# A change to a kernel

A Trainium2 kernel in raw Bass. Each change is traced through the code before it is run; then its result is given, and at the end why.

## The inputs

The reference program's inputs, by name, type and shape:

~~~text
x: float32 [16, 256, 320]
ctx_2048: float32 [16, 256, 512]
fside_S_0: float32 [256]
L0_xattn_Wq: float32 [320, 320]
L0_xattn_Wk: float32 [512, 320]
L0_xattn_Wv: float32 [512, 320]
L0_xattn_Wk_ip: float32 [512, 320]
L0_xattn_Wv_ip: float32 [512, 320]
L0_xattn_Wout: float32 [320, 320]
L0_xattn_bout: float32 [320]
L1_xattn_W_q: float32 [320, 320]
L1_xattn_W_k: float32 [512, 320]
L1_xattn_W_v: float32 [512, 320]
L1_xattn_W_k_ip: float32 [512, 320]
L1_xattn_W_v_ip: float32 [512, 320]
L1_xattn_W_out: float32 [320, 320]
L1_xattn_b_out: float32 [320]
~~~

## The kernel

This version passes the check below. Parts that the changes do not touch are left out, as marked.

~~~python
from contextlib import ExitStack
import concourse.bass as bass
from concourse import mybir
F32 = mybir.dt.float32
F32R = mybir.dt.float32r
I32 = mybir.dt.int32
ALU = mybir.AluOpType
ACT = mybir.ActivationFunctionType
AX = mybir.AxisListType
B, S, C, CD, H, D = 16, 256, 320, 512, 20, 16
T = 256
HG = 4
NGRP = H // HG
SLOT = 32
CK, CC = 112, (0, 112, 208)
TWICE = 3 * CK - C
CO, TWICE_O = (0, 112, 209), 3 * CK - C - 1
MT = [(0, 112), (112, 112), (224, 96)]
OF_GROUP = ((0,), (0, 1), (1,), (1, 2), (2,))
KC = CD // 128
Q_PARTS = (0, 1, 0)
K_PARTS = (0, 0, 1)
KQ, KM = 65, 65
STACKS = 2 * len(Q_PARTS)
LEAD, ROWS = 11, 2
SCALE = float(D) ** -0.5
EPS = 1e-12
ROOT_STEPS, ROOT_SEED = 12, float(0x5f3759df)
NP = 8
S1, G1 = B * H, B * NGRP
T0, T1 = -2 * H, 2 * S1 + 4 * H
NT0, NI0, NV0, TRK0 = 77, T - 77, D + 1, KM + 4
NT, NI, NV, TRK1 = T - 4, 4, D + 6, KM + 2
N2 = NT - 128
NIP = B * NI
NS, NZ = 4, 6
# ... lines 37 to 49 left out
NORM, ONCE = -9, -6
ROOTS = tuple(range(2 * H, 2 * H + 32, 4))
FILL0, WV0, WO0 = 4 - H, (-7 - H, -3 - H), -8
WQ_IN, WQ_HI, WQ_LO = S1 - 39, S1 - 35, S1 - 34
WK_IN, WK_HI, WK_LO = S1 - 38, S1 - 33, S1 - 32
WV_IN, WV_HI, WV_LO = S1 - 28, S1 - 24, S1 - 23
WO_IN, WO_HI, WO_LO = S1 + 35, S1 + 41, (S1 + 43, S1 + 46, S1 + 49)
MASKS_IN, SMALL = S1 - 21, S1 - 19
ONES_OF = (S1 - 18, S1 + 2)
def of0(t, off):
    b, r = divmod(t - off, H)
    return b + 1 if r == 0 and 0 <= b + 1 < B else None
def of1(t, off):
    return of0(t - S1, off)
def at0(t, name, *at):
    for b in range(B):
        off = LATE0.get(b, AT0).get(name, AT0[name])
        for n in at:
            off = off[n]
        if t == off + H * (b - 1):
            return b
    return None
def slot1(b, name, *at):
    off = LATE1.get(b, AT1).get(name, AT1[name])
    for n in at:
        off = off[n]
    return off
def at1(t, name, *at):
    for b in range(B):
        if t - S1 == slot1(b, name, *at) + H * (b - 1):
            return b
    return None
def both(t, off0, off1):
    return fore(of0(t, off0), of1(t, off1))
def fore(b0, b1):
    return [b for b in (b0, None if b1 is None else B + b1) if b is not None]
def due_group(t, off, lo=0, hi=2 * G1):
    g, r = divmod(t - off, HG)
    return g if r == 0 and lo <= g < hi else None
def stacked(b):
    return 16 * STACKS * b + (16 if b > B else 0)
def mrows(g):
    return 16 * (g // 2 + 1)
class Ring:
    def __init__(self, banks):
        self.banks, self.freed, self.until, self.bank = banks, [None] * len(banks), [T0] * len(banks), {}
    def take(self, key, freed, until, among):
        n = min(range(among), key=lambda i: self.until[i])
        free, self.freed[n], self.until[n] = self.freed[n], freed, until
        self.bank[key] = self.banks[n]
        return self.bank[key], free
def product(e, out, pairs):
    for n, (lhs, rhs) in enumerate(pairs):
        ins = e.matmul(out, lhs, rhs, start=(n == 0), stop=(n == len(pairs) - 1))
    return ins
def product3(e, out, lhs, rhs, cut_l, cut_r, chunks):
    return product(e, out, [(cut_l(lhs[i], c), cut_r(rhs[j], c)) for c in range(chunks) for i, j in ((0, 0), (1, 0), (0, 1))])
def semaphores(nc, ctx, names):
    return {n: ctx.enter_context(nc.semaphore("s_" + n)) for n in names.split()}
def whole(w_dr):
    return w_dr.rearrange("(k p) n -> p k n", p=128)
def build(nc, ctx, a, parts_h, sel_h, rows_h, vall, x1, x1_t, out):
    def tiles(stack):
        def sb(name, shape, dt=F32):
            return stack.enter_context(nc.sbuf_tensor(name, shape, dt))
        def pair(name, shape):
            return sb(name + "H", shape, F32R), sb(name + "L", shape, F32R)
        return sb, pair
    with ExitStack() as raw:
        sb, _ = tiles(raw)
        WQR, WKR, WVR, WOR = ([sb(f"{n}R{i}", [128, k, C]) for i in range(2)] for n, k in (("WQ", 3), ("WK", KC), ("WV", KC), ("WO", 3)))
    sb, pair = tiles(ctx)
    WQ, WK, WV, WO = pair("WQ", [128, 3, C]), pair("WK", [128, KC, C]), pair("WV", [128, KC, C]), pair("WO", [128, 3, C])
    IDENT, MASK, HALF = sb("IDENT", [128, 128]), sb("MASK", [128, 2]), sb("HALF", [128, NIP])
    XT, XTS = sb("XT", [128, 3, S]), pair("XTS", [128, 3, S])
    CT, CTS = sb("CT", [128, KC, T]), pair("CTS", [128, KC, T])
    QKF, PARTS = sb("QKF", [128, 3, 2 * S]), sb("PARTS", [128, 3, 2, 2 * S], F32R)
    QS, KS = sb("QS", [TRK0, H, S], F32R), sb("KS", [TRK0, H, T], F32R)
    MX, MN, NH = sb("MX", [128, 2, 2, 2 * HG]), sb("MN", [128, 2, 2, 4 * HG], F32R), sb("NH", [128, 2, 8 * HG])
    P, PVS = sb("P", [128, NP, 2 * S]), sb("PVS", [128, 2 * S])
    HS, HT, XB = sb("HS", [128, 2, C + 1]), pair("HT", [128, 3, S]), sb("XB", [128, 2, C])
    VB = sb("VB", [128, 2, 2, H, SLOT])
    KIP, RN = sb("KIP", [128, 3, NIP]), sb("RN", [128, 2, NIP])
    ZS = [sb(f"ZS{k}", [128, S]) for k in range(3)]
    with ExitStack() as first:
        sb, pair = tiles(first)
        with ExitStack() as raw:
            WVIR = [raw.enter_context(nc.sbuf_tensor(f"WVIR{i}", [128, KC, C], F32)) for i in range(2)]
        WVI = pair("WVI", [128, KC, C])
        VA, TA, ST = sb("VA", [NT0, 2, H, SLOT]), sb("TA", [128, 2, 2 * S]), sb("ST", [128, 2, 2 * S])
        SN, TMP = sb("SN", [128, 2, 2, NI0]), sb("TMP", [128, 2, 2, NI0])
# ... lines 141 to 144 left out
        YT = sb("YT", [128, 3, S])
    with ExitStack() as second:
        sb, pair = tiles(second)
        PH = sb("PH", [128, NS, 2 * S], F32R)
        sb("in_wvi0", [128, 128])
        VMASK, E21 = sb("VMASK", [80, C]), sb("E21", [128, SLOT])
        sb("in_wvi", [128, 32])
        SC, RZ = sb("SC", [128, 3, 2, 80]), sb("RZ", [128, 2, H])
        sb("in_va", [128, 118])
        VIP = sb("VIP", [80, 2, C + 1])
        PM, ZP = sb("PM", [128, 2, 2 * S]), sb("ZP", [128, 2, 2 * S])
        GH, GL = sb("GH", [128, 2, 3, 128], F32R), sb("GL", [128, 2, 3, 128], F32R)
        ZS += [sb(f"ZS{k}", [128, S]) for k in range(3, 5)]
        sb("in_tp", [128, 58])
        ON1, FU, NRM = sb("ON1", [128, 2, 2, H * NV]), sb("FU", [128, 5, 2, 80]), sb("NRM", [128, 4, 2, H])
        PT, FM = sb("PT", [80, S]), sb("FM", [128, 3, 2, H])
    ZS += [PVS[:, S:2 * S]]
    def bank(name):
        return ctx.enter_context(nc.psum_tensor(name, [128, 512], F32))
    NAT = [bank(f"NAT{k}") for k in range(2)]
    TR = [bank(f"TR{k}") for k in range(2)]
    PV = bank("PV")
    ring = Ring([bank(f"MISC{k}") for k in range(2)] + [bank("GP")])
    GP = ring.banks[2]
    def take(key, freed, t, slots=None):
        return ring.take(key, freed, t + (slots or (1.3 if t < S1 else 0.8)), 3 if t < S1 - 2 else 2)
    flat = P[:, :, :].rearrange("p r n -> p (r n)")
    ki_raw, vi_raw = (flat[:, n:n + KC * C].rearrange("p (k n) -> p k n", n=C) for n in (0, KC * C))
    CIP, SQ = (flat[:, n:n + KC * NIP].rearrange("p (k n) -> p k n", n=NIP) for n in (2 * KC * C, 2 * KC * C + KC * NIP))
    ONES, VALL = flat[:, 3072:3200], flat[0:NIP, 3200:3200 + C]
    q = semaphores(nc, ctx, "w_q w_k w_v w_o w_rest sel x_in c_in xn_in spilled0 spilled1 spilled2 stack0 stack1 stack2 stack3 stack4 "
                   "mrow0 mrow1 mxw0 mxw1 store store_t fill clear clear_q w_hi w_lo xt_hi xt_lo ct_hi ct_lo qk qk_f qk_hi qk_lo "
                   "tl tpm texp tp tpt tpts g0 g0s snm sn stm st vm v nat mx nh nm tr sum exp pv pvs ont on "
                   "rec num hs hst ht_hi ht_lo om y yt yts w_cip w_ip once once_s once_q norm rn vall_out "
                   "sel_h clear1 w1_q w1_k w1_v w1_o w1_m w1_hi w1_lo ready pads vfix gr vc gh gl ctn vip_in vip sc tail ph pm gp zp zs "
                   "cmb xl_in g0z fill0 nrm fu fexp tx ptt pt")
    FILLS = 6
    block = ctx.enter_context(nc.Block())
    XL = XT[:, :, :].rearrange("p c s -> p (c s)")[:, 0:2 * C].rearrange("p (a c) -> p a c", c=C)
    def of_v(b):
        return 3 * min(b, B) + 2 * max(b - B, 0)
    def heads_of(b):
        return ON1[:, b % 2, :, :].rearrange("p a (h s) -> p a h s", s=NV)
    def tr_free(e, s):
        if s >= 2:
            e.wait_ge(q["sum"] if s - 2 < S1 else q["exp"], s - 1)
    def root_step(e, b, n):
        z, y, w = NRM[:, 0, :, :], NRM[:, 1, :, :], NRM[:, 2, :, :]
        if n == 0:
# ... lines 194 to 197 left out
            e.tensor_scalar(z, heads_of(b)[:, :, :, D + 5], 1e-30, None, ALU.max).then_inc(q["nrm"], 1)
            return
        e.wait_ge(q["nrm"], ROOT_STEPS * b + n)
        if n == 1:
            e.tensor_scalar(w.bitcast(I32), z.bitcast(I32), 1, None, ALU.logical_shift_right).then_inc(q["nrm"], 1)
        elif n == 2:
            e.tensor_scalar(y.bitcast(I32), w.bitcast(I32), -1.0, ROOT_SEED, ALU.mult, ALU.add).then_inc(q["nrm"], 1)
        elif n % 3 == 0:
            e.tensor_tensor(w, y, z, ALU.mult).then_inc(q["nrm"], 1)
        elif n % 3 == 1:
            e.scalar_tensor_tensor(w, w, -0.5, y, ALU.mult, ALU.mult).then_inc(q["nrm"], 1)
        else:
            e.scalar_tensor_tensor(y, w, 1.5, y, ALU.add, ALU.mult).then_inc(q["nrm"], 1)
    def parts_low(e, b, m):
        mn = MT[m][1]
        e.tensor_tensor(PARTS[0:mn, m, 1, :], QKF[0:mn, m, :], PARTS[0:mn, m, 0, :].bitcast(F32), ALU.subtract).then_inc(q["qk_lo"], 1)
    @block.tensor
    def _(e):
        for t in range(T0, T1):
# ... lines 217 to 237 left out
                k, free = take(("sn", b), (q["sn"], b + 1), t, 0.6)
                e.wait_ge(*free)
                e.wait_ge(q["g0s"], b + 1)
                e.wait_ge(q["tpts"], b + 1)
                for i in range(2):
                    ins = e.matmul(k[:, i * NI0:(i + 1) * NI0], TPT[:, i * 128:(i + 1) * 128], G0[:, NT0:T], start=True, stop=True)
                ins.then_inc(q["snm"], 1)
                k, free = take(("st", b), (q["st"], b + 1), t, 0.9)
                e.wait_ge(*free)
                for i in range(2):
                    ins = e.matmul(k[:, i * S:(i + 1) * S], G0[:, i * 128:(i + 1) * 128], TPT[:, :], start=True, stop=True)
                ins.then_inc(q["stm"], 1)
            s = t + LEAD
            if 0 <= s < 2 * S1:
                b, h = divmod(s, H)
                if s == 0:
                    e.wait_ge(q["w_rest"], 3 * 16)
                    e.wait_ge(q["clear"], 3)
                    e.wait_ge(q["clear_q"], 1)
                if h % HG == 0:
                    e.wait_ge(q[f"stack{h // HG}"], stacked(b + 1))
                if s >= 2:
                    e.wait_ge(q["mx"], s - 1)
                if s >= S1 + 2:
                    e.wait_ge(q["sc"], s - S1 - 1)
                for i in range(2):
                    ins = e.matmul(NAT[s % 2][:, i * T:(i + 1) * T], QS[0:KQ, h, i * 128:(i + 1) * 128],
                                   KS[0:KQ, h, :], start=True, stop=True)
                ins.then_inc(q["nat"], 1)
            s = t
            if 0 <= s < 2 * S1:
                b, h = divmod(s, H)
                if h % HG == 0:
                    e.wait_ge(q[f"mrow{s // HG % 2}"], mrows(s // HG))
                    if b == 0:
                        e.wait_ge(q["sel"], 16)
                tr_free(e, s)
                w, t1 = (TRK0, T) if b < B else (TRK1, NT)
                for i in range(2):
                    t_i = min((i + 1) * 128, t1)
                    ins = e.matmul(TR[s % 2][0:t_i - i * 128, i * S:(i + 1) * S], KS[0:w, h, i * 128:t_i],
                                   QS[0:w, h, :], start=True, stop=True)
                ins.then_inc(q["tr"], 1)
            s = t - 2 - S1
            if 0 <= s < S1:
                b, h = divmod(s, H)
                p, k = b % 2, s % NS
                if s == 0 and ring.freed[2]:
                    e.wait_ge(*ring.freed[2])
                if h == 0:
                    e.wait_ge(q["gl"], 3 * (b + 1))
                e.wait_ge(q["ph"], s + 1)
                if s:
                    e.wait_ge(q["zp"], s)
                p0, p1 = PH[:, k, 0:S], PH[0:N2, k, S:2 * S]
                product(e, GP[:, 0:S], [(GH[:, p, 0, :], p0), (GL[:, p, 0, :], p0)])
                product(e, GP[:, S:2 * S], [(GH[:, p, 1, :], p0), (GL[:, p, 1, :], p0), (GH[0:N2, p, 2, :], p1),
                                            (GL[0:N2, p, 2, :], p1)]).then_inc(q["gp"], 1)
            g = due_group(t, HG + 1, 0, G1)
            if g is not None:
                b, hg = divmod(g, NGRP)
                heads = [(j, HG * hg + j, (HG * g + j) % NP) for j in range(HG)]
                if hg == 0:
                    e.wait_ge(q["v"], 3 * (b + 1))
                e.wait_ge(q["exp"], HG * g + HG)
                if g:
                    e.wait_ge(q["pvs"], g)
                for j, h, r in heads:
                    e.matmul(PV[SLOT * j:SLOT * (j + 1), 0:S], VA[:, b % 2, h, :], P[0:NT0, r, 0:S], start=True, stop=True)
                for i in range(2):
                    for j, h, r in heads:
                        ins = e.matmul(PV[SLOT * j:SLOT * (j + 1), S:2 * S], VB[:, b % 2, i, h, :], P[:, r, i * S:(i + 1) * S],
                                       start=i == 0, stop=i == 1)
                ins.then_inc(q["pv"], 1)
            g = due_group(t, HG + 3, G1)
            if g is not None:
                b, hg = divmod(g - G1, NGRP)
                heads = [(j, HG * hg + j, HG * (g - G1) + j) for j in range(HG)]
# ... lines 316 to 328 left out
            for m, off in enumerate(AT0["k"]):
                b = of0(t, off)
                if b is not None:
                    (m0, mn), k = MT[m], ring.bank["qk", b, m]
                    if m == 0:
                        if b == 0:
                            e.wait_ge(q["w_k"], 32)
                        e.wait_ge(q["c_in"], 16 * (b + 1))
                    product(e, k[0:mn, S:S + NT0], [(WKR[0][:, c, m0:m0 + mn], CT[:, c, 0:NT0]) for c in range(KC)])
                    product(e, k[0:mn, S + NT0:S + T],
                            [(WKR[1][:, c, m0:m0 + mn], CT[:, c, NT0:T]) for c in range(KC)]).then_inc(q["qk"], 1)
            for m, off in enumerate(AT1["k"]):
                b = of1(t, off)
                if b is not None:
                    (m0, mn), k = MT[m], ring.bank["qk", B + b, m]
                    if m == 0:
                        if b == 0:
                            e.wait_ge(q["w1_lo"], 2)
                        e.wait_ge(q["ct_lo"], B + b + 1)
                    product3(e, k[0:mn, S:S + NT], WK, CTS, lambda w, c: w[:, c, m0:m0 + mn], lambda x, c: x[:, c, 0:NT], KC).then_inc(q["qk"], 1)
            b = at1(t, "ptt")
            if b is not None:
# ... lines 351 to 413 left out
            if b is not None:
                k, free = take(("g0", b), (q["g0s"], b + 1), t)
                e.wait_ge(*free)
                product(e, k[0:NT0, 0:NI0], [(CT[:, c, 0:NT0], CT[:, c, NT0:T]) for c in range(KC)]).then_inc(q["g0"], 1)
            b = of0(t, AT0["tpt"])
            if b is not None:
# ... lines 420 to 438 left out
            for n, off in enumerate(AT1["v"]):
                b = of1(t, off)
                if b is not None:
                    t0, w_n = ((0, 128), (128, N2))[n]
                    k, free = take(("v", B + b, n), (q["v"], of_v(B + b) + n + 1), t)
                    e.wait_ge(*free)
# ... lines 445 to 447 left out
            for n, off in enumerate(AT1["gr"]):
                b = of1(t, off)
                if b is not None:
                    k, free = take(("gr", b, n), (q["gl"], 3 * b + (2, 3)[n]), t, 1.4)
                    e.wait_ge(*free)
                    if n == 0:
                        product3(e, k[:, 0:T], CTS, CTS, lambda x, c: x[:, c, 0:128], lambda y, c: y[:, c, :], KC).then_inc(q["gr"], 1)
                    else:
                        product3(e, k[0:N2, 0:128], CTS, CTS, lambda x, c: x[:, c, 128:NT], lambda y, c: y[:, c, 128:T], KC).then_inc(q["gr"], 1)
            if t == NORM:
                k, free = take("rnm", (q["rn"], 1), t)
                e.wait_ge(*free)
                e.wait_ge(q["once_q"], 1)
                e.wait_ge(q["fill"], FILLS)
                product(e, k[:, 0:NIP], [(ONES, SQ[:, c, :]) for c in range(KC)]).then_inc(q["norm"], 1)
            if t == ONCE:
                k, free = take("kip", (q["once_s"], 2), t)
                e.wait_ge(*free)
                e.wait_ge(q["w_ip"], 32)
                for m, (m0, mn) in enumerate(MT):
                    ins = product(e, k[0:mn, m * NIP:(m + 1) * NIP], [(ki_raw[:, c, m0:m0 + mn], CIP[:, c, :]) for c in range(KC)])
                ins.then_inc(q["once"], 1)
                k, free = take("vall", (q["once_s"], 3), t)
                e.wait_ge(*free)
                product(e, k[0:NIP, 0:C], [(CIP[:, c, :], vi_raw[:, c, :]) for c in range(KC)]).then_inc(q["once"], 1)
    @block.scalar
    def _(e):
        e.wait_ge(q["w_q"], 48)
        e.wait_ge(q["clear"], 1)
        e.copy(WQ[0][0:CK, :, :], WQR[1][0:CK, :, :]).then_inc(q["w_hi"], 1)
        e.wait_ge(q["x_in"], 48)
        for c in range(3):
            e.copy(XTS[0][0:CK, c, :], XT[0:CK, c, :]).then_inc(q["xt_hi"], 1)
        for t in range(T0, T1):
            s = t + LEAD - 1 - S1
            if 0 <= s < S1:
                b, h = divmod(s, H)
                if s == 0:
                    e.wait_ge(q["pv"], G1 - NGRP)
                if h == 0 and b >= 3:
                    e.wait_ge(q["fu"], 8 * (b - 3) + 2)
                e.wait_ge(q["mx"], S1 + s + 1)
                e.mul(SC[:, b % 3, :, NI * h:NI * h + NI], NAT[s % 2][:, :].rearrange("p (a t) -> p a t", a=2)[:, :, NT:T], SCALE).then_inc(q["sc"], 1)
            g = due_group(t, HG + 4, 0, G1)
            if g is not None:
                b, hg = divmod(g, NGRP)
                if b >= 2 and hg == 0:
                    e.wait_ge(q["hs"], b - 1)
                e.wait_ge(q["ont"], g + 1)
                e.copy(ON0[:, b % 2, :, :, :].rearrange("p v a (h s) -> p (v a) h s", s=NV0)[:, :, HG * hg:HG * hg + HG, :],
                       ring.bank["on", g][:, :].rearrange("p (v h s) -> p v h s", v=4, s=SLOT)[:, :, :, 0:NV0]).then_inc(q["on"], 1)
            g = due_group(t, HG + 5, G1)
            if g is not None:
                b, hg = divmod(g - G1, NGRP)
                if g == G1:
                    e.wait_ge(q["hs"], B)
                if b >= 2 and hg == 0:
                    e.wait_ge(q["tx"], b - 1)
                e.wait_ge(q["ont"], g + 1)
                e.copy(heads_of(b)[:, :, HG * hg:HG * hg + HG, :],
                       ring.bank["on", g][:, 0:256].rearrange("p (v h s) -> p v h s", v=2, s=SLOT)[:, :, :, 0:NV]).then_inc(q["on"], 1)
            b = at0(t, "hst")
            if b is not None:
                for i in range(2):
# ... lines 512 to 514 left out
                    e.copy(HT[0][0:CK, :, i * 128:(i + 1) * 128],
                           ring.bank["hst", b, i][0:CK, 0:384].rearrange("p (c q) -> p c q", c=3)).then_inc(q["ht_hi"], 1)
            b = of0(t, AT0["sem"])
            if b is not None:
                if b >= 2:
                    e.wait_ge(q["mx"], H * (b - 1))
                    e.wait_ge(q["sum"], H * (b - 1))
                e.wait_ge(q["snm"], b + 1)
                e.copy(SN[:, b % 2, :, :], ring.bank["sn", b][:, 0:2 * NI0].rearrange("p (a t) -> p a t", a=2)).then_inc(q["sn"], 1)
                e.wait_ge(q["stm"], b + 1)
                e.copy(ST[:, b % 2, :], ring.bank["st", b][:, :]).then_inc(q["st"], 1)
            s = t
            if 0 <= s < 2 * S1:
                if s == 0:
                    e.wait_ge(q["once"], 2)
                    e.wait_ge(q["norm"], 1)
                    e.wait_ge(q["vall_out"], 16)
                if s >= NP and s % HG == 0:
                    e.wait_ge(q["pv"], (s - NP) // HG + 1)
                if s < S1:
                    e.wait_ge(q["sum"], s + 1)
                    e.activation(P[:, s % NP, :], TA[:, s % 2, :], ACT.Exp, scale=SCALE).then_inc(q["exp"], 1)
                else:
                    e.wait_ge(q["tr"], s + 1)
                    e.activation(P[:, s % NP, :], TR[s % 2][:, :], ACT.Exp, scale=SCALE).then_inc(q["exp"], 1)
                    if s - S1 >= NS:
                        e.wait_ge(q["gp"], s - S1 - NS + 1)
                    e.wait_ge(q["exp"], s + 1)
                    e.copy(PH[:, s % NS, :], P[:, s % NP, :]).then_inc(q["ph"], 1)
            for off, lo, hi, width in ((HG + 1, 0, G1, 2 * S), (HG + 3, G1, 2 * G1, S)):
                g = due_group(t, off, lo, hi)
                if g is not None:
                    if g:
                        e.wait_ge(q["ont"], g)
                    e.wait_ge(q["pv"], g + 1)
                    e.copy(PVS[:, 0:width], PV[:, 0:width]).then_inc(q["pvs"], 1)
            for m in range(3):
                for b in both(t, AT0["k"][m], AT1["k"][m]):
                    mn, k, w = MT[m][1], ring.bank["qk", b, m], S + T if b < B else S + NT
                    if b and m == 0:
                        e.wait_ge(q["qk_lo"], 3 * b)
                        if b <= B:
                            e.wait_ge(q["tl"], b)
                        if b == B:
                            e.wait_ge(q["once_s"], 2)
                    if b:
                        e.wait_ge(q[f"spilled{m}"], 32 * b)
                    e.wait_ge(q["qk"], 3 * b + m + 1)
                    if b < B:
                        e.copy(QKF[0:mn, m, 0:w], k[0:mn, 0:w]).then_inc(q["qk_f"], 1)
                        e.copy(PARTS[0:mn, m, 0, 0:w], k[0:mn, 0:w]).then_inc(q["qk_hi"], 1)
                    else:
                        ip = KIP[0:mn, m, NI * (b - B):NI * (b - B) + NI]
                        e.copy(QKF[0:mn, m, w:S + T], ip)
                        e.copy(QKF[0:mn, m, 0:w], k[0:mn, 0:w])
# ... lines 570 to 578 left out
            if b is not None:
                if b == 0:
                    e.wait_ge(q["store_t"], 48 * B)
                else:
                    e.wait_ge(q["hst"], 2 * (B + b))
                e.wait_ge(q["ptt"], b + 1)
                e.copy(PT[:, :], ring.bank["ptt", b][0:80, 0:S]).then_inc(q["pt"], 1)
            for i in range(2):
                b = at1(t, "hst", i)
                if b is not None:
# ... lines 589 to 592 left out
                    e.copy(HT[0][0:CK, :, i * 128:(i + 1) * 128],
                           ring.bank["hst", b, i][0:CK, 0:384].rearrange("p (c q) -> p c q", c=3)).then_inc(q["ht_hi"], 1)
            for i in range(2):
                b = at0(t, "yt", i)
                if b is not None:
# ... lines 598 to 600 left out
                    e.copy(YT[0:CK, :, i * 128:(i + 1) * 128],
                           ring.bank["yt", b, i][0:CK, 0:384].rearrange("p (c q) -> p c q", c=3)).then_inc(q["yts"], 1)
            for c in range(3):
                for b in both(t, AT0["xts"] + c, AT1["xts"] + c):
# ... lines 605 to 633 left out
            if b is not None:
                e.wait_ge(*((q["stm"], b) if b else (q["g0z"], 1)))
                e.wait_ge(q["g0"], b + 1)
                e.mul(G0[:, NT0:T], ring.bank["g0", b][0:NT0, 0:NI0], 0.5).then_inc(q["g0s"], 1)
            b = of0(t, AT0["tpt"])
            if b is not None:
                e.wait_ge(q["tpt"], b + 1)
                e.copy(TPT[:, :], ring.bank["tpt", b][0:NT0, 0:S]).then_inc(q["tpts"], 1)
            for n, off in enumerate(AT0["v"]):
                b = of0(t, off)
                if b is not None:
# ... lines 645 to 652 left out
                    if n == 1:
                        e.mul(dst, src, IPONE[:, 0:1]).then_inc(q["v"], 1)
                    else:
                        e.copy(dst, src).then_inc(q["v"], 1)
            for n, off in enumerate(AT1["v"]):
                b = of1(t, off)
                if b is not None:
# ... lines 660 to 665 left out
                    e.wait_ge(q["vm"], of_v(B + b) + n + 1)
                    e.copy(VB[0:w_n, b % 2, n, :, 0:D], ring.bank["v", B + b, n][0:w_n, 0:C].rearrange("p (h d) -> p h d", d=D)).then_inc(q["v"], 1)
            for n, off in enumerate(AT1["gr"]):
                b = of1(t, off)
                if b is not None:
# ... lines 671 to 679 left out
                    if n == 0:
                        e.copy(GH[:, p, 0, :], k[:, 0:128]).then_inc(q["gh"], 1)
                        e.mul(GH[:, p, 1, 0:N2], k[:, 128:NT], 2.0).then_inc(q["gh"], 1)
                    else:
                        e.copy(GH[0:N2, p, 2, 0:N2], k[0:N2, 0:N2]).then_inc(q["gh"], 1)
            if t == WV0[0]:
                e.wait_ge(q["w_v"], 32)
# ... lines 687 to 693 left out
            if t == ONCE:
# ... lines 695 to 698 left out
                e.wait_ge(q["once"], 2)
                e.copy(VALL, ring.bank["vall"][0:NIP, 0:C]).then_inc(q["once_s"], 1)
            if t == WQ_HI:
                e.wait_ge(q["w1_q"], 48)
# ... lines 703 to 715 left out
    def _(e):
# ... lines 717 to 723 left out
        e.memset(G0[:, :], 0.0).then_inc(q["g0z"], 1)
        e.memset(KS[0:KQ, :, :].bitcast(F32), 0.0).then_inc(q["clear"], 1)
        for t in range(T0, T1):
            for m, off in enumerate(AT0["k"]):
# ... lines 728 to 730 left out
            for n, off in enumerate(AT1["gl"]):
                b = of1(t, off)
                if b is not None:
                    k, p = ring.bank["gr", b, n], b % 2
                    if n == 0 and b >= 2:
                        e.wait_ge(q["gp"], H * (b - 1))
                    e.wait_ge(q["gh"], 3 * b + (2, 3)[n])
                    if n == 0:
                        e.tensor_tensor(GL[:, p, 0, :], k[:, 0:128], GH[:, p, 0, :].bitcast(F32), ALU.subtract).then_inc(q["gl"], 1)
                        e.scalar_tensor_tensor(GL[:, p, 1, 0:N2], k[:, 128:NT], 2.0, GH[:, p, 1, 0:N2].bitcast(F32), ALU.mult,
                                               ALU.subtract).then_inc(q["gl"], 1)
                    else:
                        e.tensor_tensor(GL[0:N2, p, 2, 0:N2], k[0:N2, 0:N2], GH[0:N2, p, 2, 0:N2].bitcast(F32), ALU.subtract).then_inc(q["gl"], 1)
            for i in range(2):
                for b in fore(at0(t, "htl"), at1(t, "htl", i)):
                    if b:
                        e.wait_ge(q["om"], 2 * (b - 1) + i + 1)
                    e.wait_ge(q["ht_hi"], 2 * b + i + 1)
                    e.tensor_tensor(HT[1][0:CK, :, i * 128:(i + 1) * 128],
                                    ring.bank["hst", b, i][0:CK, 0:384].rearrange("p (c q) -> p c q", c=3),
                                    HT[0][0:CK, :, i * 128:(i + 1) * 128].bitcast(F32), ALU.subtract).then_inc(q["ht_lo"], 1)
            for i in range(2):
                for b in fore(at0(t, "y", i), at1(t, "y", i)):
                    x = XB
                    if b == 2 * B - 1:
                        x = XL
                        e.wait_ge(q["xl_in"], 16)
                    elif i == 0:
                        e.wait_ge(q["xn_in"], 16 * (b + 1))
                    e.wait_ge(q["om"], 2 * b + i + 1)
                    e.tensor_tensor(x[:, i, :], ring.bank["om", b, i][:, 0:C], x[:, i, :], ALU.add).then_inc(q["y"], 1)
            s = t + LEAD
            if 0 <= s < 2 * S1:
                b, h = divmod(s, H)
                g, j, k = s // HG, h % HG, s % 2
                v = NAT[k][:, :].rearrange("p (a t) -> p a t", a=2)
                if j == 0 and g >= 2:
                    e.wait_ge(q["nh"], 2 * (g - 1))
                if s >= 2:
                    e.wait_ge(q["mx"], s - 1)
                e.wait_ge(q["nat"], s + 1)
                if s < S1:
                    e.tensor_reduce(MX[:, g % 2, 0, 2 * j:2 * j + 2], v[:, :, 0:NT0], AX.X, ALU.max)
                    if h == 0:
                        e.wait_ge(q["sn"], b + 1)
                    for i in range(2):
                        ins = e.tensor_tensor_reduce(TMP[:, k, i, :], v[:, i, NT0:T], SN[:, b % 2, i, :], 1.0, -3.0e38, ALU.add, ALU.max,
                                                     MX[:, g % 2, 1, 2 * j + i:2 * j + i + 1])
                    ins.then_inc(q["mx"], 1)
                else:
                    e.tensor_reduce(MX[:, g % 2, 0, 2 * j:2 * j + 2], v[:, :, 0:NT], AX.X, ALU.max).then_inc(q["mx"], 1)
            g = due_group(t, HG - LEAD)
            if g is not None:
                p, n = g % 2, 2 if g < G1 else 1
                top = MX[:, p, 0:n, :].rearrange("p n c -> p (n c)")
                if g >= 2:
                    e.wait_ge(q["nm"], g - 1)
                e.wait_ge(q["mx"], HG * g + HG)
                e.tensor_scalar(MN[:, p, 0, 0:8 * n], top, -1.0, None, ALU.mult).then_inc(q["nh"], 1)
            g = due_group(t, HG - LEAD + 2)
            if g is not None:
# ... lines 792 to 797 left out
            if g is not None:
                p, n = g % 2, 2 if g < G1 else 1
                top = MX[:, p, 0:n, :].rearrange("p n c -> p (n c)")
                e.wait_ge(q["nh"], 2 * g + 1)
                e.scalar_tensor_tensor(MN[:, p, 1, 0:8 * n], top, -1.0, MN[:, p, 0, 0:8 * n].bitcast(F32), ALU.mult, ALU.subtract).then_inc(q["nh"], 1)
            for n in range(ROOT_STEPS // 2):
                b = at1(t, "rs", 0, n)
# ... lines 805 to 807 left out
            if b is not None:
                if b == 0:
                    e.wait_ge(q["hs"], B)
                    e.wait_ge(q["pv"], G1)
                else:
                    e.wait_ge(q["tx"], b)
                e.wait_ge(q["on"], G1 + NGRP * (b + 1))
                e.reciprocal(RZ[:, :, :], heads_of(b)[:, :, :, D]).then_inc(q["cmb"], 1)
            F = [FU[:, k, :, :].rearrange("p a (h n) -> p a h n", n=4) for k in range(5)]
            b = at1(t, "inv")
            if b is not None:
                e.wait_ge(q["nrm"], ROOT_STEPS * (b + 1))
                e.wait_ge(q["cmb"], 2 * b + 1)
                e.scalar_tensor_tensor(NRM[:, 3, :, :], RZ[:, :, :], 1.0 / EPS, NRM[:, 1, :, :], ALU.mult, ALU.min).then_inc(q["cmb"], 1)
            b = at1(t, "f0")
            if b is not None:
# ... lines 824 to 826 left out
                e.tensor_tensor(F[0], heads_of(b)[:, :, :, D + 1:D + 5], NRM[:, 3, :, :].unsqueeze(3).broadcast_to([128, 2, H, 4]),
                                ALU.mult).then_inc(q["fu"], 1)
            b = at1(t, "f2")
            if b is not None:
                e.wait_ge(q["sc"], H * (b + 1))
                e.wait_ge(q["fu"], 8 * b + 1)
                e.tensor_tensor(FU[:, 2, :, :], FU[:, 0, :, :], SC[:, b % 3, :, :], ALU.add).then_inc(q["fu"], 1)
                e.wait_ge(q["fu"], 8 * b + 2)
                e.tensor_reduce(FM[:, 0, :, :], F[2], AX.X, ALU.max).then_inc(q["fu"], 1)
# ... lines 836 to 848 left out
            if b is not None:
                e.wait_ge(q["fu"], 8 * b + 6)
                for i in range(2):
                    e.scalar_tensor_tensor(F[1][:, i, :, :], F[4][:, i, :, :], MASK[:, i:i + 1], FM[:, 2, i, :].unsqueeze(2).broadcast_to([128, H, 4]),
                                           ALU.mult, ALU.mult).then_inc(q["fu"], 1)
            b = at1(t, "tx")
            if b is not None:
                e.wait_ge(q["hst"], 2 * (B + b))
                e.tensor_tensor(HS[:, :, 0:C].rearrange("p a (h d) -> p a h d", d=D), heads_of(b)[:, :, :, 0:D],
                                RZ[:, :, :].unsqueeze(3).broadcast_to([128, 2, H, D]), ALU.mult).then_inc(q["tx"], 1)
            b = of1(t, AT1["ctn"])
            if b is not None:
                if b == 0:
                    e.wait_ge(q["rn"], 3)
                e.wait_ge(q["c_in"], 16 * (B + b + 1))
                e.tensor_tensor(CT[:, :, NT:T], CT[:, :, NT:T], RN[:, 1, NI * b:NI * b + NI].unsqueeze(1).broadcast_to([128, KC, NI]),
                                ALU.mult).then_inc(q["ctn"], 1)
            s = t
            if 0 <= s < S1:
                b, h = divmod(s, H)
                if h == 0:
                    e.wait_ge(q["st"], b + 1)
                if s >= 2:
                    e.wait_ge(q["exp"], s - 1)
                e.wait_ge(q["tr"], s + 1)
                ins = e.tensor_tensor(TA[:, s % 2, :], TR[s % 2][:, :], ST[:, b % 2, :], ALU.add)
                if s >= S1 - 2:
                    ins.then_inc(q["tail"], 1)
                    e.wait_ge(q["tail"], s - S1 + 3)
                    ins = e.memset(TR[s % 2][96:128, S:2 * S], 0.0)
                ins.then_inc(q["sum"], 1)
            s = t - 2 - S1
            if 0 <= s < S1:
                if s >= 2:
                    e.wait_ge(q["zs"], s - 1)
                e.wait_ge(q["pm"], s + 1)
                e.wait_ge(q["gp"], s + 1)
                e.tensor_tensor(ZP[:, s % 2, :], GP[:, :], PM[:, s % 2, :], ALU.mult).then_inc(q["zp"], 1)
            for n in range(ROOT_STEPS // 2):
                b = at1(t, "rs", 1, n)
                if b is not None:
                    root_step(e, b, 2 * n + 1)
            s = t - 1 - S1
            if 0 <= s < S1:
                if s >= 2:
                    e.wait_ge(q["zp"], s - 1)
                e.wait_ge(q["ph"], s + 1)
                e.scalar_tensor_tensor(PM[:, s % 2, :], P[:, (S1 + s) % NP, :], 2.0, PH[:, s % NS, :].bitcast(F32), ALU.mult,
                                       ALU.subtract).then_inc(q["pm"], 1)
            b = of0(t, AT0["num"])
            if b is not None:
                if b:
                    e.wait_ge(q["hs"], b)
                e.wait_ge(q["on"], NGRP * (b + 1))
                for v in range(2):
                    e.reciprocal(R1[:, v, :, :], ON0[:, b % 2, v, :, :].rearrange("p a (h s) -> p a h s", s=NV0)[:, :, :, D]).then_inc(q["rec"], 1)
                e.wait_ge(q["rec"], 4 * b + 2)
                for i in range(2):
                    e.tensor_scalar(R1[:, 1, i, :], R1[:, 1, i, :], MASK[:, i:i + 1], None, ALU.mult).then_inc(q["rec"], 1)
            b = of0(t, AT0["tl"])
            if b is not None:
                lg = ring.bank["tl", b][:, 0:2 * NT0].rearrange("p (a t) -> p a t", a=2)
                if b:
                    e.wait_ge(q["tp"], b)
                e.wait_ge(q["tl"], b + 1)
                e.tensor_reduce(TPM[:, 0, :], lg, AX.X, ALU.max, negate=True).then_inc(q["tpm"], 1)
                e.wait_ge(q["tpm"], 3 * b + 1)
                e.tensor_scalar(TPM[:, 1, :], TPM[:, 0, :], SCALE, None, ALU.mult).then_inc(q["tpm"], 1)
            b = of0(t, AT0["norm"])
            if b is not None:
# ... lines 919 to 921 left out
                e.tensor_tensor(TP[:, :, :], TP[:, :, :], TPM[:, 3, :].unsqueeze(2).broadcast_to([128, 2, NT0]),
                                ALU.mult).then_inc(q["tp"], 1)
            if t == FILL0:
                e.wait_ge(q["fill0"], 2)
# ... lines 926 to 941 left out
            if t == NORM:
                e.wait_ge(q["norm"], 1)
                e.tensor_copy(RN[:, 0, :], ring.bank["rnm"][:, 0:NIP]).then_inc(q["rn"], 1)
            if t == ROOTS[-1] + 4:
                e.wait_ge(q["once_q"], 1 + len(ROOTS))
                e.tensor_scalar(RN[:, 0, :], RN[:, 1, :], EPS, 2.0, ALU.max, ALU.mult).then_inc(q["rn"], 1)
                e.wait_ge(q["rn"], 2)
                e.reciprocal(RN[:, 1, :], RN[:, 0, :]).then_inc(q["rn"], 1)
            for p, slot in enumerate(ONES_OF):
                if t == slot:
# ... lines 952 to 954 left out
                    e.wait_ge(q["vfix"], 3 * p + 2)
                    e.memset(VB[96:N2, p, 1, :, D:D + 1], 1.0).then_inc(q["vfix"], 1)
            if t == S1 - LEAD + 1:
                e.wait_ge(q["stm"], B)
                e.wait_ge(q["sn"], B)
                for x in (GH, GL):
                    e.memset(x[:, :, 1, N2:128].bitcast(F32), 0.0).then_inc(q["pads"], 1)
                    e.memset(x[:, :, 2, N2:128].bitcast(F32), 0.0).then_inc(q["pads"], 1)
    @block.gpsimd
    def _(e):
        e.memset(QS[0:KQ, :, :].bitcast(F32), 0.0).then_inc(q["clear_q"], 1)
        e.memset(VB[:, :, :, :, :], 0.0).then_inc(q["fill0"], 1)
        e.memset(VA[:, :, :, :], 0.0).then_inc(q["fill0"], 1)
        for t in range(T0, T1):
            s = t - 2 - S1
            if 0 <= s < S1:
# ... lines 971 to 974 left out
                if s >= NZ:
                    e.wait_ge(q["pv"], G1 + (s - NZ) // HG + 1)
                e.wait_ge(q["zp"], s + 1)
                e.tensor_tensor(ZS[s % NZ][:, :], ZP[:, s % 2, 0:S], ZP[:, s % 2, S:2 * S], ALU.add).then_inc(q["zs"], 1)
            for m in range(3):
                for b in both(t, AT0["k"][m], AT1["k"][m]):
# ... lines 981 to 985 left out
            if b is not None:
                e.wait_ge(q["rec"], 4 * b + 4)
                for v in range(2):
                    x = ON0[:, b % 2, v, :, :].rearrange("p a (h s) -> p a h s", s=NV0)[:, :, :, 0:D]
                    e.tensor_tensor(x, x, R1[:, v, :, :].unsqueeze(3).broadcast_to([128, 2, H, D]), ALU.mult).then_inc(q["num"], 1)
                o = ON0[:, b % 2, :, :, :].rearrange("p v a (h s) -> p v a h s", s=NV0)
                if b:
# ... lines 993 to 1012 left out
            if b is not None:
                if b == 0:
                    e.wait_ge(q["w1_m"], 16)
                e.wait_ge(q["vip_in"], 16 * (b + 1))
                e.tensor_tensor(VIP[:, b % 2, 0:C], VIP[:, b % 2, 0:C], VMASK[:, :], ALU.mult).then_inc(q["vip"], 1)
            if t == NORM:
                e.wait_ge(q["w_cip"], 16)
                e.tensor_tensor(SQ, CIP, CIP, ALU.mult).then_inc(q["once_q"], 1)
            for n, slot in enumerate(ROOTS):
                if t == slot:
# ... lines 1023 to 1053 left out
    def _(e):
        def load_x(b):
            for c, c0 in enumerate(CC):
                src = a["x_t"][b, c0:c0 + CK, :] if b < B else x1_t[b - B, c0:c0 + CK, :]
                e.dma_start(XT[0:CK, c, :], src).then_inc(q["x_in"], 16)
        def load_ctx(b):
            e.dma_start(CT[:, :, :], a["ctx_t"][b % B].rearrange("(k q) t -> q k t", q=128)).then_inc(q["c_in"], 16)
        def load_rows(dst, w, sem):
            for c, c0 in enumerate(CC):
                e.dma_start(dst[TWICE * (c // 2):CK, c, :], w[c0 + TWICE * (c // 2):c0 + CK, :]).then_inc(sem, 16)
        def load_out(dst, w, bias, sem):
            for c, c0 in enumerate(CC):
                e.dma_start(dst[TWICE_O * (c // 2):CK - c // 2, c, :], w[c0 + TWICE * (c // 2):c0 + CK, :]).then_inc(sem, 16)
            e.dma_start(dst[CK - 1:CK, 2, :], bias).then_inc(sem, 16)
        def spill(b, m):
            m0, mn = MT[m]
            e.wait_ge(q["qk_lo"], 3 * b + m + 1)
            for i in range(2):
                e.dma_start(parts_h[b % 2, i, :, m0:m0 + mn, :].rearrange("j r t -> r j t"),
                            PARTS[0:mn, m, :, i * S:(i + 1) * S].bitcast(F32)).then_inc(q[f"spilled{m}"], 16)
        def stack(b, hg):
            h0, h1 = HG * hg, HG * hg + HG
            for r in range(len(Q_PARTS)):
                for i, dst, parts in ((0, QS, Q_PARTS), (1, KS, K_PARTS)):
                    e.dma_start(dst[16 * r:16 * r + 16, h0:h1, :].bitcast(F32),
                                parts_h[b % 2, i, parts[r], D * h0:D * h1, :].rearrange("(h d) t -> d h t", d=D)).then_inc(q[f"stack{hg}"], 16)
# ... lines 1080 to 1101 left out
        for t in range(T0, T1):
# ... lines 1103 to 1137 left out
            if b is not None:
# ... lines 1139 to 1142 left out
                if b >= 2:
                    e.wait_ge(q["hst"], 2 * (B + b - 1))
                e.dma_start(VIP[:, b % 2, 0:C], vall[NI * b:NI * b + NI, :].unsqueeze(0).broadcast_to([H, NI, C])).then_inc(q["vip_in"], 16)
            b = at0(t, "xb_in")
            if b is not None:
# ... lines 1148 to 1182 left out
            if b is not None:
                e.wait_ge(q["xt_lo"], 3 * (B + b))
                e.wait_ge(q["store_t"], 48 * min(b + (12 if b < 4 else 11), B))
                load_x(B + b)
            b = of0(t, AT0["c_in"])
# ... lines 1188 to 1215 left out
def program(nc, a, out):
    x1 = nc.dram_tensor("x1", (B, S, C), F32, kind="Internal").ap()
    x1_t = nc.dram_tensor("x1_t", (B, C, S), F32, kind="Internal").ap()
    parts = nc.dram_tensor("qk_parts", (2, 2, 2, C, S), F32, kind="Internal").ap()
    sel = nc.dram_tensor("row_sel", (6, T), F32, kind="Internal").ap()
    rows = nc.dram_tensor("max_rows", (2, 32, 128), F32, kind="Internal").ap()
    vall = nc.dram_tensor("v_ip", (B * 4, C), F32, kind="Internal").ap()
    with ExitStack() as ctx:
        build(nc, ctx, a, parts, sel, rows, vall, x1, x1_t, out)
def kernel(**inputs):
# ... lines 1226 to 1247 left out
    for name, v in arr.items():
        arrays[f"in_{name}"] = v
        args[name] = nc.dram_tensor(f"in_{name}", v.shape, mybir.dt.from_np(v.dtype), kind="ExternalInput").ap()
    out = nc.dram_tensor("out_0", (B, S, C), F32, kind="ExternalOutput").ap()
# ... lines 1252 to 1255 left out
~~~

## The check

Each version is built for the chip and then run in the instruction-level simulator with its race detector on. The run must end, and the outputs must be finite and agree with the reference within bounds. A version can fail by a data race, a semaphore race, a deadlock, NaN or inf, wrong values, a read of memory that it has not written, or a refusal by the build. The simulator fills memory that was never written with NaN and refuses most reads of bytes that still belong to an earlier tile.

## Change 1, to the kernel above

~~~diff
--- before.py
+++ after.py
@@ -165,7 +165,10 @@
     TR = [bank(f"TR{k}") for k in range(2)]
     PV = bank("PV")
     ring = Ring([bank(f"MISC{k}") for k in range(2)] + [bank("GP")])
-    GP = ring.banks[2]
+    def nat_bank(s):
+        return NAT[s % 2 if s < S1 else 0]
+    def gp_bank(s):
+        return (ring.banks[2], NAT[1])[s % 2]
     def take(key, freed, t, slots=None):
         return ring.take(key, freed, t + (slots or (1.3 if t < S1 else 0.8)), 3 if t < S1 - 2 else 2)
     flat = P[:, :, :].rearrange("p r n -> p (r n)")
@@ -256,12 +259,14 @@
                     e.wait_ge(q["clear_q"], 1)
                 if h % HG == 0:
                     e.wait_ge(q[f"stack{h // HG}"], stacked(b + 1))
-                if s >= 2:
+                if s >= S1:
+                    e.wait_ge(q["mx"], s)
+                elif s >= 2:
                     e.wait_ge(q["mx"], s - 1)
-                if s >= S1 + 2:
-                    e.wait_ge(q["sc"], s - S1 - 1)
+                if s > S1:
+                    e.wait_ge(q["sc"], s - S1)
                 for i in range(2):
-                    ins = e.matmul(NAT[s % 2][:, i * T:(i + 1) * T], QS[0:KQ, h, i * 128:(i + 1) * 128],
+                    ins = e.matmul(nat_bank(s)[:, i * T:(i + 1) * T], QS[0:KQ, h, i * 128:(i + 1) * 128],
                                    KS[0:KQ, h, :], start=True, stop=True)
                 ins.then_inc(q["nat"], 1)
             s = t
@@ -287,11 +292,14 @@
                 if h == 0:
                     e.wait_ge(q["gl"], 3 * (b + 1))
                 e.wait_ge(q["ph"], s + 1)
-                if s:
-                    e.wait_ge(q["zp"], s)
+                if s == 1:
+                    e.wait_ge(q["mx"], S1)
+                if s >= 2:
+                    e.wait_ge(q["zp"], s - 1)
+                g = gp_bank(s)
                 p0, p1 = PH[:, k, 0:S], PH[0:N2, k, S:2 * S]
-                product(e, GP[:, 0:S], [(GH[:, p, 0, :], p0), (GL[:, p, 0, :], p0)])
-                product(e, GP[:, S:2 * S], [(GH[:, p, 1, :], p0), (GL[:, p, 1, :], p0), (GH[0:N2, p, 2, :], p1),
+                product(e, g[:, 0:S], [(GH[:, p, 0, :], p0), (GL[:, p, 0, :], p0)])
+                product(e, g[:, S:2 * S], [(GH[:, p, 1, :], p0), (GL[:, p, 1, :], p0), (GH[0:N2, p, 2, :], p1),
                                             (GL[0:N2, p, 2, :], p1)]).then_inc(q["gp"], 1)
             g = due_group(t, HG + 1, 0, G1)
             if g is not None:
@@ -487,7 +495,7 @@
                 if h == 0 and b >= 3:
                     e.wait_ge(q["fu"], 8 * (b - 3) + 2)
                 e.wait_ge(q["mx"], S1 + s + 1)
-                e.mul(SC[:, b % 3, :, NI * h:NI * h + NI], NAT[s % 2][:, :].rearrange("p (a t) -> p a t", a=2)[:, :, NT:T], SCALE).then_inc(q["sc"], 1)
+                e.mul(SC[:, b % 3, :, NI * h:NI * h + NI], nat_bank(S1 + s)[:, :].rearrange("p (a t) -> p a t", a=2)[:, :, NT:T], SCALE).then_inc(q["sc"], 1)
             g = due_group(t, HG + 4, 0, G1)
             if g is not None:
                 b, hg = divmod(g, NGRP)
@@ -763,7 +771,7 @@
             if 0 <= s < 2 * S1:
                 b, h = divmod(s, H)
                 g, j, k = s // HG, h % HG, s % 2
-                v = NAT[k][:, :].rearrange("p (a t) -> p a t", a=2)
+                v = nat_bank(s)[:, :].rearrange("p (a t) -> p a t", a=2)
                 if j == 0 and g >= 2:
                     e.wait_ge(q["nh"], 2 * (g - 1))
                 if s >= 2:
@@ -883,7 +891,7 @@
                     e.wait_ge(q["zs"], s - 1)
                 e.wait_ge(q["pm"], s + 1)
                 e.wait_ge(q["gp"], s + 1)
-                e.tensor_tensor(ZP[:, s % 2, :], GP[:, :], PM[:, s % 2, :], ALU.mult).then_inc(q["zp"], 1)
+                e.tensor_tensor(ZP[:, s % 2, :], gp_bank(s)[:, :], PM[:, s % 2, :], ALU.mult).then_inc(q["zp"], 1)
             for n in range(ROOT_STEPS // 2):
                 b = at1(t, "rs", 1, n)
                 if b is not None:
~~~

### Trace

1. The diff, in order.
   - `GP` is removed. `nat_bank(s)` gives `NAT[s % 2]` for `s < S1` and `NAT[0]` afterwards. `gp_bank(s)` gives ring bank 2 for even local s and `NAT[1]` for odd.
   - PE nat: from `s >= S1` the waits are `mx >= s` and, for `s > S1`, `sc >= s - S1`. The output is `nat_bank(s)`.
   - PE gp: the wait `zp >= s` becomes `zp >= s - 1` from s = 2, plus `mx >= S1` at s = 1. The output is `gp_bank(s)`.
   - ScalarE `SC` scaling reads `nat_bank(S1 + s)`.
   - VectorE max reads `nat_bank(s)`.
   - VectorE `ZP` reads `gp_bank(s)`.

2. Constants: H = 20, B = 16, S1 = 320, G1 = 80, LEAD = 11, NS = 6, NP = 8. S1 is even, so layer 0 ends with s = 318 in NAT[0] and s = 319 in NAT[1]. Each bank is [128, 512] fp32, one 2 KiB bank. Both `GP` halves fill columns 0:512, which fits. All four engine operand kinds stay as before (PE writes PSUM, VectorE has one PSUM input in `ZP`, ScalarE reads PSUM). No allocation grows.

3. Can the nat matmul overwrite NAT[0] while it is being read?
   - s = 320 (t = 309): it waits `mx >= 320`, so the maxima of 318 and 319 are done. ScalarE reads no NAT bank for layer 0.
   - s = 321 (t = 310): it waits `mx >= 321` and `sc >= 1`. These cover VectorE's reduce of 320 and ScalarE's scaling of local 0.
   - s = 400: it waits `mx >= 400` and `sc >= 80`, which cover 399 and local 79.
   - s = 639: it waits `mx >= 639` and `sc >= 319`.
   Each semaphore rises once per head, attached to the reading instruction. This closes for both readers.

4. Do VectorE and ScalarE meet in NAT[0]? The scaling waits `mx >= S1 + s + 1`, after that head's reduce. The next reduce waits `nat >= s + 1`, and that matmul waited for the scaling. The three accesses are serial, so there is no bank collision.

5. Who still holds NAT[1] when gp starts there? Local s = 1 runs at t = 323. The last nat product in NAT[1] is s = 319, issued at t = 308 on the same engine, whose matmuls complete in program order by the Trainium skill's TensorE page. Its last readers are the reduce and the `tensor_tensor_reduce` carrying the 320th `mx` increment. The earlier `tensor_reduce` of that head has no increment of its own, but it precedes the incrementing one on VectorE's FIFO queue. `if s == 1: e.wait_ge(q["mx"], S1)` closes it. From s = 320 on, nat never touches NAT[1].

6. Ring bank 2: local s = 0 at t = 322 waits `ring.freed[2]`. From t = 318 `take` chooses among two banks, so no later tile lands there. Local 1 does not use that bank. Local 2 does, and waits `zp >= 1`, the reader of local 0. Local 3 waits `zp >= 2`, the reader of local 1 in NAT[1]. Local 319 waits `zp >= 318`, the reader of local 317. Every reuse distance is two heads, and the wait matches.

7. Accumulation bits: the first product into columns 0:S finishes before the second starts. The second's `start` clears the bits of the whole bank and leaves the data, and the first half gets no later accumulating matmul. VectorE waits `gp >= s + 1`, carried by the last matmul of both halves. The two banks differ, so gp for s + 1 can run beside the `ZP` read of s.

8. The looser `zp` wait may have protected something else. `PH[:, s % NS]` is read by `PM` on VectorE, while ScalarE overwrites it at local s guarded by `gp >= s - 5`, which covers only the PE readers.
   - For s = 11, the slot was last used by local 5, so `pm` 5 must be over.
   - ScalarE waits `tr >= 332` before its exp of local 11. On PE, that tr product follows gp of local 8 (t = 330).
   - Gp 8 now waits `zp >= 7`, so ZP 6 is done, hence `pm` 6 through its own wait, hence `pm` 5 before it.
   - In general gp s-3 gives zp through s-5, and s-6 is needed. The old wait gave one more; one head of cover remains.

9. `P` slots: local s reuses s - 8. The wait at `s % HG == 0` is on `pv`. The PE lines between zs and pv for layer 1 are left out (316 to 328), so that link is not shown. Step 8 covers the `PM` reader anyway: before tr s, zp through s-5 is done, which includes `pm` of s-8.
   `PM` and `ZP` reuse is guarded on VectorE by `zp >= s - 1` and `zs >= s - 1`. `GL` waits `gp >= H * (b - 1)`, which remains a completion of the product.

10. Does the tighter nat wait close a cycle? PE at t needs the scaling of s - 1. For s = 330, t = 319, that is local 9, made by ScalarE at t = 319 at the top of its loop body. So PE at t now needs ScalarE to have finished t - 1, where before it needed only t - 2. It also needs VectorE's reduce of t - 1, which needs the nat product PE issued at t - 1.
    ScalarE at t - 1 needs tr (PE t - 1), sum (VectorE t - 1), and qk and pv (PE at the same offsets). VectorE at t - 1 needs gp of local t - 3 - S1, PE t - 1, and zs of two heads earlier. None of these points to PE at t.

11. First trip of that chain: ScalarE's top at t = 310 also waits `pv >= 75`, which is group 74, PE t = 5 + 296 = 301. It is earlier. At b = 3 ScalarE's top at t = 370 waits `fu >= 2`, the f2 step of b = 0. Its last input group is copied at t = 9 + 4·84 = 345, leaving 24 turns for the root steps and f0. The exact slots in AT1 are left out, but `NRM` and `RZ` must be free again for the next batch 20 turns later, so the chain is likely over before t = 370.

12. Another ScalarE dependency is `hs >= B` at t = 329 and `tx` at later batches. Their producers' slots are left out. A producer placed a turn later than its consumer would now lock, where it did not before. The zs wait `pv >= G1 + 1` (gpsimd t = 328) is met by PE at t = 327, and P reuse (ScalarE at t = s) by PE at t = s - 1, so the visible ones have their turn.

13. Name checks: in the PE block `g = gp_bank(s)` is replaced by `g = due_group(...)` before its next use. VectorE keeps `k = s % 2` for `TMP`. No printed line still uses `GP`. The new semaphore waits are on monotonic counters, each raised by one engine.

14. Weighing: every NAT and GP access pair has a matching wait. The riskiest new access is gp of local 1 into NAT[1], closed by `e.wait_ge(q["mx"], S1)`. For NAT[0] as a single bank it is `sc >= s - S1` with `mx >= s`. The remaining doubt is a lock through an unprinted slot, since ScalarE has lost one turn of slack. The forecast is a pass.

Verdict before the run: it passes the check (chance of passing: 86 in 100).

### Result

The version failed with a data race.

~~~text
RaceCondition: Single-core race (core 0)
WRITE(PH) without proper synchronization with prior op READ(PH) which is DVE instruction #4002, but this WRITE is only synchronized with DVE instructions through #4000.
Prior Instruction I-29718 : DVE TensorScalarPtr wait:S[s_ph]>=308 out=[dt.float32@PM_set+512:[[1024, 128], [1, 512]]] in=[dt.float32@P_set+1536:[[4096, 128], [1, 512]], 2, dt.float32@PH_set+1536:[[2048, 128], [1, 512]]] op0=AluOpType.mult reverse0=False op1=AluOpType.subtract reverse1=False apply_transpose=False is_tensor_scalar_addr=False is_scalar_tensor_tensor=True is_tensor_tensor_scan=False negate_second_output=False  update:S[s_pm]++1
Current Instruction I-21030 : ACT TensorCopy wait:S[s_exp]>=632 out=[dt.float32r@PH_set+1536:[[2048, 128], [1, 512]]] in=[dt.float32@P_set+3584:[[4096, 128], [1, 512]]]  update:S[s_ph]++1
~~~

## Trying a fix

The ScalarE write waits `exp >= 632`: `e.copy(PH[:, s % NS, :], ...)` of local 311. The VectorE read waits `ph >= 308`: `PM` of local 307. `NS` is 4, not step 8's 6, so both use slot 3, offset 1536. `gp >= 308` covers only PE. `tr` 311 follows gp 308, which formerly waited `zp >= 308`, hence `pm` 307. The change's `zp >= s - 1` gives 307: `ZP` 306, which VectorE issues at t = 628 before `PM` 307. Earlier heads were covered by `mx`; its last wait, `mx >= 640` at ScalarE's t = 629, reaches only the reduce of t = 628, before that `PM`. The copy must wait for the slot's last `PM`: `pm >= s - S1 - NS + 1`. Waiting there keeps the two-head `zp` distance. `PM` is the only printed VectorE reader of `PH`; `P` reuse is eight heads, still covered.

~~~diff
--- before.py
+++ after.py
@@ -548,4 +548,5 @@
                     if s - S1 >= NS:
                         e.wait_ge(q["gp"], s - S1 - NS + 1)
+                        e.wait_ge(q["pm"], s - S1 - NS + 1)
                     e.wait_ge(q["exp"], s + 1)
                     e.copy(PH[:, s % NS, :], P[:, s % NP, :]).then_inc(q["ph"], 1)
~~~

For local 311 the copy now waits `pm >= 308`, raised by the named read itself; every reuse gets the same guard, beside the `gp` wait for PE. No lock should follow: VectorE makes that `pm` at t = 628 from `ph` of t = 627, while the copy runs at t = 631. No space is added. The remaining doubt is a second race or bank use in left-out lines that the looser `zp` wait exposed. Chance of passing: 90 in 100.

The patched version passed the check.

The run bears out that the failing version lacked only this order: with `pm >= s - S1 - NS + 1` added, no further race or lock shows. It was not run on a chip. The patch cures the fault, because the copy now waits for the read itself. The two GP banks and the two-head `zp` distance stay. Restoring `zp >= s` on PE would also cover it, but gives up that distance.

## Why change 1 failed

A compute write into a reused slot must be ordered after every other engine's last read of it, by waits or explicit drains that reach that read, directly or through other engines. Before the change, PE's `zp >= s` supplied VectorE's share through three links: `tr` after `gp`, `gp` after `ZP`, `ZP` after `PM`. A chip could be harmed too: the Trainium skill's architecture page calls unsynchronised access by independent engines a real hazard.

The trace in hindsight. Step 2 is wrong: it states "NS = 6", while the kernel prints `NS, NZ = 4, 6`; 6 is NZ. Step 8 raised the right question, found the right lines, and correctly derived that gp of s-3 gives zp through s-5. It then compared this with "s-6 is needed" and closed with "one head of cover remains". The wrong slot count also made two of its readings false: the printed guard is `gp >= s - 3`, not `gp >= s - 5`, and the slot of local 11 was last used by local 7, not local 5. With four slots the needed read is s-4, so the new wait is one head short and the old one fitted exactly.

The one trip that step 8 worked through was s = 11, where the nat product's `mx` wait still covers the read. Counted with four slots, a late trip, s = 311 with nat and `SC` scaling ended, would have shown the hole before the run.

Step 9's reach over P slots, eight heads back, stands. Step 14 repeated the false closure by leaving only a lock as doubt.

To carry over. When a change loosens a wait, recheck every buffer whose reuse relied on it indirectly, using the slot count read from its definition, and test the final trips where other streams' waits have ended.
